# A change to a kernel

A Trainium2 kernel in raw Bass. Each change is traced through the code before it is run; then its result is given, and at the end why.

## The inputs

The reference program's inputs, by name, type and shape:

~~~text
x: float32 [32, 32, 512]
ctx_768: float32 [32, 257, 384]
mask_BxS_bk0: bool [32, 32]
L0_xattn_Wq: float32 [512, 512]
L0_xattn_Wkv: float32 [1024, 384]
L0_attn_Wq: float32 [512, 1024]
L0_attn_bq: float32 [1024]
L0_attn_Wk: float32 [512, 1024]
L0_attn_bk: float32 [1024]
L0_attn_Wv: float32 [512, 1024]
L0_attn_bv: float32 [1024]
L0_attn_Wb: float32 [512, 16]
L0_attn_bb: float32 [16]
L0_attn_Wfd: float32 [512, 16]
L0_attn_bfd: float32 [16]
L0_attn_fast_decay_bias: float32 [16]
L0_attn_Wsd: float32 [512, 16]
L0_attn_bsd: float32 [16]
L0_attn_slow_decay_bias: float32 [16]
L0_attn_Wfg: float32 [512, 16]
L0_attn_bfg: float32 [16]
L0_attn_Wsg: float32 [512, 16]
L0_attn_bsg: float32 [16]
L0_attn_Wg: float32 [512, 1024]
L0_attn_bg: float32 [1024]
L0_attn_onorm_w: float32 [64]
L0_attn_Wo: float32 [1024, 512]
L0_attn_bo: float32 [512]
L0_attn_resonance_flux: float32 []
L0_ffn_router_w: float32 [512, 8]
L0_ffn_gate_proj: float32 [8, 512, 1408]
L0_ffn_up_proj: float32 [8, 512, 1408]
L0_ffn_down_proj: float32 [8, 1408, 512]
~~~

## The kernel

This version passes the check below. Parts that the changes do not touch are left out, as marked.

~~~python
# ... lines 1 to 7 stand in the diff
ACT = mybir.ActivationFunctionType
AX = mybir.AxisListType
P = 128
B, N, C = 32, 32, 512
TOK = B * N
NT = TOK // P
BT = P // N
KC = C // P
# ... lines 16 to 19 left out
H, DK = 16, 64
HC = H * DK // P
HALF = TOK // 2
TH = HALF // P
BH = B // 2
SG = BH * H // P
BS = P // H
# ... lines 27 to 36 stand in the diff
    def link(self, ins):
        self.n += 1
        ins.then_inc(self.sem, 1)
        self.eng.wait_ge(self.sem, self.base + self.n)
# ... lines 41 to 47 stand in the diff
        own, added, res_ready, var_ready, std_ready = sem("own"), sem("added"), sem("res"), sem("varr"), sem("stdr")
        xn_ready, tr_done, copied = sem("xnr"), sem("tr"), sem("cp")
        b = before or {}
        with nc.Block() as block:
            @block.sync
            def _(sp):
# ... lines 54 to 56 left out
            def _(pool):
# ... lines 58 to 60 left out
            def _(dve):
# ... lines 62 to 64 left out
                for t in range(NT):
                    if residual_T is not None:
                        dve.wait_ge(res_ready, t + 1)
                        nc.vector.tensor_tensor(x_nat[:, t, :], x_nat[:, t, :], psum[2 + t % 2], ALU.add).then_inc(added, 1)
                        dve.wait_ge(added, t + 1)
                    ins = nc.vector.bn_stats(stats[:, t, :], x_nat[:, t, :])
# ... lines 71 to 79 left out
                for t in range(NT):
                    nc.vector.tensor_scalar(xn[:, t, :], x_nat[:, t, :], mv[:, t, 0:1], rs[:, t:t + 1],
                                            ALU.subtract, ALU.mult).then_inc(xn_ready, 1)
            @block.scalar
            def _(act):
                act.wait_ge(var_ready, 1)
                nc.scalar.activation(std[:, :], var[:, :], ACT.Sqrt).then_inc(std_ready, 1)
                for t in range(NT):
                    act.wait_ge(tr_done, t + 1)
                    nc.scalar.copy(xnT[:, :, t * P:(t + 1) * P],
                                   psum[t % 2].rearrange("p (k n) -> p k n", k=KC)).then_inc(copied, 1)
            @block.tensor
            def _(pe):
                if "tensor" in b:
                    b["tensor"](pe)
                if residual_T is not None:
                    for t in range(NT):
                        if t >= 2:
                            pe.wait_ge(added, t - 1)
                        for k in range(KC):
                            mm = pe.transpose(psum[2 + t % 2][:, k * P:(k + 1) * P],
                                              residual_T[:, k, t * P:(t + 1) * P], ident[:, :])
                        mm.then_inc(res_ready, 1)
                for t in range(NT):
# ... lines 104 to 106 left out
                    for k in range(KC):
                        mm = pe.transpose(psum[t % 2][:, k * P:(k + 1) * P], xn[:, t, k * P:(k + 1) * P], ident[:, :])
                    mm.then_inc(tr_done, 1)
                if after is not None:
                    pe.wait_ge(copied, NT)
                    after(pe)
# ... lines 113 to 119 stand in the diff
        v_last = sb("v_last", [B, C])
        block_mask = sb("block_mask", [P, HG, N])
        qT = sb("qT", [P, KC, TOK])
        oT = sb("oT", [P, KC, TOK])
        mask_u8 = ctx.enter_context(nc.sbuf_tensor("mask_u8", [P, NT], U8))
        x_in, w_in, consts, vl_done, vl_copied, vl_out = (sem("x_in"), sem("xw_in"), sem("consts"), sem("vl_done"),
                                                          sem("vl_copied"), sem("vl_out"))
        def load(sp):
            sp.dma_start(x_nat[:, :, :], d["x"].rearrange("(t p) c -> p t c", p=P)).then_inc(x_in, 16)
# ... lines 129 to 135 left out
        def constants(pool):
            ones = nc.gpsimd.memset(ident[:, :], 0.0)
            ones.then_inc(consts, 1)
            pool.wait_ge(consts, 1)
            nc.gpsimd.affine_select(out=ident[:, :], in_=ident[:, :], compare_op=ALU.not_equal, fill=1.0, base=0,
# ... lines 141 to 145 left out
        def mask_rows(dve, ch):
            dve.wait_ge(x_in, 32)
            ch.link(nc.vector.tensor_copy(mask_scale[:, :], mask_u8[:, :]))
            ch.link(nc.vector.tensor_scalar(mask_scale[:, :], mask_scale[:, :], DX ** -0.5, None, ALU.mult))
            dve.wait_ge(vl_done, 1)
            nc.vector.tensor_copy(v_last[:, :], ps[7][0:B, :]).then_inc(vl_copied, 1)
        def last_values(pe):
            pe.wait_ge(w_in, 48)
            pe.wait_ge(consts, 2)
            for k in range(KY):
                mm = pe.matmul(ps[7][0:B, :], ctx_last[:, k, :], wkv[:, k, C:2 * C], start=(k == 0), stop=(k == KY - 1))
            mm.then_inc(vl_done, 1)
        layer_norm(nc, "n1_", x_nat, xnT, ident, ps, row_scale=mask_scale[:, :],
                   before={"sync": load, "gpsimd": constants, "vector": mask_rows, "tensor": last_values})
        q_done, q_copied = sem("q_done"), sem("q_copied")
        with nc.Block() as block:
            @block.tensor
            def _(pe):
                for i in range(2 * KC):
                    c, hf = i % KC, i // KC
                    if i >= 4:
                        pe.wait_ge(q_copied, i - 3)
                    for k in range(KC):
                        mm = pe.matmul(ps[i % 4], wq[:, k, c * P:(c + 1) * P], xnT[:, k, hf * HALF:(hf + 1) * HALF],
# ... lines 170 to 172 left out
            def _(dve):
                for i in range(2 * KC):
                    c, hf = i % KC, i // KC
                    dve.wait_ge(q_done, i + 1)
                    nc.vector.tensor_copy(qT[:, c, hf * HALF:(hf + 1) * HALF], ps[i % 4]).then_inc(q_copied, 1)
        attend(nc, d, ps, ident, wkv, block_mask, qT, oT, vl_out)
        layer_norm(nc, "n2_", x_nat, xnT, ident, ps, residual_T=oT)
# ... lines 180 to 186 stand in the diff
        v_tail = [sb(f"v_tail{s}", [1, C]) for s in range(2)]
        q_blocks = [sb(f"q_blocks{s}", [P, KC, HG, N]) for s in range(2)]
        prob = [sb(f"prob{s}", [P, KC, M]) for s in range(2)]
        probT = [sb(f"probT{s}", [P, 2, C]) for s in range(2)]
        probT_tail = [sb(f"probT_tail{s}", [1, C]) for s in range(2)]
# ... lines 192 to 206 left out
        with nc.Block() as block:
            @block.sync
            def _(sp):
# ... lines 210 to 221 left out
            def _(pe):
                def keys_values(b, s, r):
# ... lines 224 to 233 left out
                    for m in range(2):
                        for k in range(KY):
                            mm = pe.matmul(ps[4 + m], ctxT[s][:, k, m * P:(m + 1) * P], wkv[:, k, C:2 * C],
# ... lines 237 to 244 left out
                def apply(b, s, values_ahead):
                    pe.wait_ge(norm_done, b + 1)
                    for m in range(3):
# ... lines 248 to 250 left out
                        bank = [6, 4, 5][m]
# ... lines 252 to 278 left out
            def _(act):
                def step(b, s, r):
                    for c in range(KC):
                        act.wait_ge(k_done, b * KC + c + 1)
                        nc.scalar.copy(kT[s][:, c, :], ps[c][:, 0:M]).then_inc(k_copied, 1)
                    if not (isinstance(b, int) and b < 2):
                        act.wait_ge(o_done, b - 1)
                    for m in range(2):
                        act.wait_ge(v_done, b * 2 + m + 1)
                        nc.scalar.copy(val[s][:, m, :], ps[4 + m]).then_inc(v_copied, 1)
# ... lines 289 to 294 left out
            def _(dve):
# ... lines 296 to 335 left out
                    softmax(i * 2 + 3, 1)
                take(B - 1, 1)
# ... lines 338 to 344 stand in the diff
        g_bias, g_bias2 = sb("g_bias", [NG * H, 1]), sb("g_bias2", [NG * H, 1])
        head_cols = sb("head_cols", [P, HC, H])
# ... lines 347 to 349 left out
        gates = sb("gates", [NG * H, TOK])
        qq = sb("qq", [H, TOK])
# ... lines 352 to 361 left out
        with nc.Block() as block:
            @block.sync
            def _(sp):
# ... lines 365 to 389 left out
            def _(pool):
# ... lines 391 to 399 left out
            def _(pe):
                for hf in range(2):
                    cols = slice(hf * HALF, (hf + 1) * HALF)
                    n = hf * JOBS
                    for part in (0, 1, 3, 2):
                        if hf == 0:
# ... lines 406 to 419 left out
                    if hf:
                        pe.wait_ge(qq_used, hf)
                    for c in range(HC):
                        pe.wait_ge(sq_done, hf * HC + c + 1)
                        pe.matmul(ps[6][0:H, :], head_cols[:, c, :], q_sq[c % 2][:, :],
                                  start=(c == 0), stop=(c == HC - 1)).then_inc(qq_mm, 1)
                    pe.wait_ge(pj_used, (hf + 1) * JOBS)
                    for t in range(hf * TH, (hf + 1) * TH):
                        tc = tile_cols(t)
                        for j in range(PAIRS):
# ... lines 430 to 433 left out
                            bank = [ps[2 + 2 * (m % 2)], ps[3 + 2 * (m % 2)]]
# ... lines 435 to 440 left out
                            elif j < 6:
                                for i in range(4):
                                    for a in range(2):
                                        rows, c = slice(a * DK, (a + 1) * DK), (j - 4) * 4 + i
                                        mm = pe.matmul(bank[a][:, i * P:(i + 1) * P], vT[rows, c, tc], vT[rows, c, tc],
                                                       start=True, stop=True)
                            else:
                                for c in range(HC):
                                    mm = pe.transpose(bank[c // 4][:, (c % 4) * P:(c % 4 + 1) * P], vT[:, c, tc], ident[:, :])
                            mm.then_inc(pair_done, 1)
            def take_pair(eng, copy, a, t, j):
                m = t * PAIRS + j
                eng.wait_ge(pair_done, m + 1)
                bank = ps[2 + 2 * (m % 2) + a]
# ... lines 455 to 457 left out
                if j == 6:
                    copy(v_nat[:, t, a * 512:(a + 1) * 512], bank).then_inc(used, 1)
                    return
                for b in range(BT):
                    rows = slice(b * N, (b + 1) * N)
                    if j < 4:
                        dst = gram[t % 2][rows, 2 * j:2 * j + 2, a, 0:2, :]
                        src = bank.rearrange("p (i e b n) -> p i e b n", i=2, e=2, b=BT)[rows, :, :, b, :]
                    else:
                        dst = gram[t % 2][rows, (j - 4) * 4:(j - 3) * 4, a, 2, :]
                        src = bank.rearrange("p (i b n) -> p i b n", i=4, b=BT)[rows, :, b, :]
                    ins = copy(dst, src)
                ins.then_inc(used, 1)
            @block.vector
            def _(dve):
                dve.wait_ge(w_in[3], 16 * (2 * NG + 2))
                nc.vector.tensor_tensor(g_bias[:, :], g_bias[:, :], g_bias2[:, :], ALU.add).then_inc(bias_done, 1)
                for hf in range(2):
                    for c in range(HC):
                        dve.wait_ge(pj_used, hf * JOBS + HC + c + 1)
                        if hf * HC + c >= 2:
                            dve.wait_ge(qq_mm, hf * HC + c - 1)
                        nc.vector.tensor_tensor(q_sq[c % 2][:, :], kqT[:, c, 1, :], kqT[:, c, 1, :], ALU.mult).then_inc(sq_done, 1)
                    dve.wait_ge(qq_mm, (hf + 1) * HC)
                    nc.vector.tensor_copy(qq[:, hf * HALF:(hf + 1) * HALF], ps[6][0:H, :]).then_inc(qq_used, 1)
                    for t in range(hf * TH, (hf + 1) * TH):
# ... lines 484 to 486 left out
            def _(act):
                for hf in range(2):
                    cols = slice(hf * HALF, (hf + 1) * HALF)
                    if hf:
                        act.wait_ge(pair_done, hf * TH * PAIRS)
                    n = hf * JOBS
# ... lines 493 to 504 left out
                    for t in range(hf * TH, (hf + 1) * TH):
                        for j in range(PAIRS):
                            take_pair(act, nc.scalar.copy, 1, t, j)
# ... lines 508 to 514 stand in the diff
        coef = sb("r_coef", [P, SG, N, 2 * N])
        outw = sb("r_outw", [P, SG, 2 * N, N])
        prod = sb("r_prod", [P, 2 * SG, N, 2 * N])
# ... lines 518 to 522 left out
        blank = sb("r_blank", [P, C]) if hf == 0 else None
# ... lines 524 to 543 left out
        def bc(ap, shape):
            return ap.to_broadcast([P] + shape)
        with nc.Block() as block:
            @block.sync
            def _(sp):
                sp.dma_start(rf[:, :], d["rf"].to_broadcast([P, 1])).then_inc(loaded, 16)
                for s in range(SG):
                    for i in range(BS):
                        b = (hf * SG + s) * BS + i
# ... lines 553 to 557 left out
                if hf == 0:
                    sp.wait_ge(blanked, 1)
                    sp.dma_start(d["x_slots"].rearrange("(s p) c -> p s c", p=P),
                                 blank[:, None, :].to_broadcast([P, TILES, C])).then_inc(blank_out, 16)
# ... lines 562 to 564 left out
                for s in range(SG):
                    seq = slice((hf * SG + s) * P, (hf * SG + s + 1) * P)
# ... lines 567 to 570 left out
            def _(pool):
# ... lines 572 to 596 left out
            def _(act):
# ... lines 598 to 603 left out
            def _(dve):
# ... lines 605 to 639 left out
                tt(cf[:, :, :, 0], beta, kap[:, :, :], ALU.subtract)
                tt(cf[:, :, :, 1], beta, kap[:, :, :], ALU.subtract)
# ... lines 642 to 694 left out
                        link(tt(cd[:, :, :], cap[u][:, :, :], gt[:, :, 1:3, t + 1], ALU.mult))
                        tt(z[:, :, 5:8], n2[:, :, :], c2[:, :, :], ALU.mult)
                        link(tt(phi[:, :, :, 0:w], psi[u][:, :, :, 0:w], bc(cd[:, :, :, None], [SG, 2, w]), ALU.mult))
# ... lines 698 to 704 stand in the diff
        gT = sb("gT", [P, HC, TOK])
        coef = [sb(f"o_coef{s}", [P, H, 2 * N]) for s in range(2)]
        outw = [sb(f"o_outw{s}", [P, BT, HC, N]) for s in range(2)]
# ... lines 708 to 715 left out
        with nc.Block() as block:
            @block.sync
            def _(sp):
# ... lines 719 to 723 left out
                sp.dma_start(bo[:, :], d["bo"].to_broadcast([P, C])).then_inc(w_in, 16)
# ... lines 725 to 737 left out
            def _(pool):
# ... lines 739 to 744 left out
            def _(pe):
                pe.wait_ge(w_in, 96)
                for n in range(2 * HC):
                    c, hf = n % HC, n // HC
                    if n >= 4:
                        pe.wait_ge(g_used, n - 3)
                    for k in range(KC):
                        mm = pe.matmul(ps[n % 4], wg[:, k, c * P:(c + 1) * P], xnT[:, k, hf * HALF:(hf + 1) * HALF],
# ... lines 753 to 789 left out
            def _(act):
                act.wait_ge(w_in, 96)
                for n in range(2 * HC):
                    c, hf = n % HC, n // HC
                    act.wait_ge(g_done, n + 1)
                    nc.scalar.activation(gT[:, c, hf * HALF:(hf + 1) * HALF], ps[n % 4], ACT.Silu, bias=bg[:, c:c + 1]).then_inc(g_used, 1)
                act.wait_ge(consts, 4)
                for t in range(NT):
                    act.wait_ge(u_done, t + 1)
                    for i in range(BT):
                        nc.scalar.copy(u[:, i, :], ps[i]).then_inc(u_copied, 1)
# ... lines 801 to 815 left out
            def _(dve):
                dve.wait_ge(w_in, 96)
                dve.wait_ge(g_used, 2 * HC)
                for t in range(NT):
                    nc.vector.tensor_tensor(x_nat[:, t, :], x_nat[:, t, :], bo[:, :], ALU.add).then_inc(x_bias, 1)
# ... lines 821 to 838 left out
                    nc.vector.tensor_tensor(x_nat[:, t, :], x_nat[:, t, :], ps[2], ALU.add).then_inc(y_used, 1)
def delta_rule(nc, d, ps, ident, x_nat, xnT, xn3):
    with nc.sbuf_tensor("v_nat", [P, NT, H * DK], F32) as v_nat:
        project(nc, d, ps, ident, xnT, v_nat)
        for hf in range(2):
            recurrence(nc, d, hf)
        outputs(nc, d, ps, x_nat, xnT, v_nat)
    layer_norm(nc, "n3_", x_nat, xnT, ident, ps, xn=xn3)
SCRATCH = {"v_last": (B, C), "gram": (TOK, H * 3 * N), "gates": ((NG + 1) * H, TOK),
           "coef": (B * H, N * 2 * N), "outw": (B * H, 2 * N * N),
           "x_slots": (TILES * P, C), "y_slots": (TILES * P, C)}
# ... lines 850 to 856 stand in the diff
        lower8, steps, tile_no = sb("lower8", [P, E, E]), sb("steps", [P, NT]), sb("tile_no", [P, TILES])
        s, best, at_best, first = sb("s", [P, NT, E]), sb("best", [P, NT]), sb("at_best", [P, NT, E]), sb("first", [P, NT])
        tops = [sb(f"top{r}", [P, NT, E]) for r in range(2)]
        chosen, left, e = sb("chosen", [P, NT, E]), sb("left", [P, NT, E]), sb("expd", [P, NT, E])
        total = sb("r_total", [P, NT])
        spread, earlier, count = sb("spread", [P, NT, E, NT]), sb("earlier", [P, NT, E]), sb("count", [P, E])
        over, tiles, cube, start = sb("over", [P, E, NT]), sb("tiles", [P, E]), sb("cube", [P, E, E]), sb("start", [P, E])
        pos, picked = sb("pos", [P, NT, E]), sb("picked", [P, NT, E])
        slot_f, seen, which = sb("slot_f", [P, 2, NT]), sb("seen", [P, TILES, E - 1]), sb("which", [P, TILES])
        changed = sb("changed", [P, TILES])
        w_in, consts, scored, own, shifted, exp_done = sem("rt_in"), sem("rt_consts"), sem("scored"), sem("rt_own"), sem("shifted"), sem("rt_exp")
        counted, ranked, slots_ready, scattered = sem("counted"), sem("ranked"), sem("slots_ready"), sem("scattered")
        wide = lambda ap: ap[:, :, None].to_broadcast([P, NT, E])
        N_CONSTS = 4 + E + NT + (E - 1) + TILES
        with nc.Block() as block:
            @block.sync
            def _(sp):
                sp.dma_start(router[:, :, :], d["router_w"].rearrange("(k p) e -> p k e", p=P)).then_inc(w_in, 16)
            @block.gpsimd
            def _(pool):
# ... lines 877 to 882 left out
                for x in range(E):
                    nc.gpsimd.memset(order[:, x:x + 1], float(E - x)).then_inc(consts, 1)
                for x in range(NT):
                    nc.gpsimd.memset(steps[:, x:x + 1], float(x * P)).then_inc(consts, 1)
                for x in range(1, E):
                    nc.gpsimd.memset(lower8[:, x, 0:x], 1.0).then_inc(consts, 1)
                for x in range(TILES):
                    nc.gpsimd.memset(tile_no[:, x:x + 1], float(x)).then_inc(consts, 1)
                pool.wait_ge(slots_ready, 1)
                for r in range(2):
                    for t in range(NT):
                        nc.gpsimd.indirect_dma_start(
                            out=d["x_slots"], out_offset=bass.IndirectOffsetOnAxis(ap=slot[:, r * NT + t:r * NT + t + 1], axis=0),
                            in_=xn3[:, t, :], in_offset=None).then_inc(scattered, 16)
                pool.wait_ge(scattered, 16 * 2 * NT)
            @block.tensor
            def _(pe):
                pe.wait_ge(w_in, 16)
                for t in range(NT):
                    for k in range(KC):
                        mm = pe.matmul(ps[0][:, t * E:(t + 1) * E], xnT[:, k, t * P:(t + 1) * P], router[:, k, :],
# ... lines 904 to 906 left out
                pe.matmul(ps[1][:, 0:NT * E], before_m[:, :], chosen[:, :, :].rearrange("p t e -> p (t e)"), start=True, stop=False)
                pe.matmul(ps[1][:, 0:NT * E], ones_m[:, :], earlier[:, :, :].rearrange("p t e -> p (t e)"), start=False, stop=True)
                pe.matmul(ps[2][:, 0:E], ones_m[:, :], count[:, :], start=True, stop=True).then_inc(ranked, 1)
            @block.scalar
            def _(act):
# ... lines 912 to 914 left out
            def _(dve):
# ... lines 916 to 919 left out
                link(nc.vector.tensor_copy(s[:, :, :], ps[0][:, 0:NT * E].rearrange("p (t e) -> p t e", e=E)))
                link(nc.vector.tensor_copy(left[:, :, :], s[:, :, :]))
                for rank in range(2):
                    top = tops[rank]
                    link(red(best[:, :], left[:, :, :], AX.X, ALU.max))
                    if rank == 0:
                        tt(e[:, :, :], s[:, :, :], wide(best), ALU.subtract).then_inc(shifted, 1)
                    link(tt(at_best[:, :, :], left[:, :, :], wide(best), ALU.is_equal))
                    link(tt(at_best[:, :, :], at_best[:, :, :], order[:, None, :].to_broadcast([P, NT, E]), ALU.mult))
# ... lines 929 to 933 left out
                link(tt(spread[:, :, :, :], chosen[:, :, :].rearrange("p t e -> p e t")[:, None, :, :].to_broadcast([P, NT, E, NT]),
                        lower8[:, :, None, :].to_broadcast([P, NT, E, NT]), ALU.mult))
# ... lines 936 to 941 left out
                link(tt(weight[:, :, :], e[:, :, :], wide(total), ALU.mult))
                dve.wait_ge(ranked, 1)
                link(tt(over[:, :, :], ps[2][:, 0:E][:, :, None].to_broadcast([P, E, NT]),
                        steps[:, None, :].to_broadcast([P, E, NT]), ALU.is_gt))
                link(red(tiles[:, :], over[:, :, :], AX.X, ALU.add))
                link(tt(cube[:, :, :], tiles[:, None, :].to_broadcast([P, E, E]), lower8[:, :, :], ALU.mult))
                link(red(start[:, :], cube[:, :, :], AX.X, ALU.add))
                link(nc.vector.scalar_tensor_tensor(pos[:, :, :], start[:, None, :].to_broadcast([P, NT, E]), float(P),
                                                    ps[1][:, 0:NT * E].rearrange("p (t e) -> p t e", e=E), ALU.mult, ALU.add))
# ... lines 951 to 953 left out
                nc.vector.tensor_copy(slot[:, :], slot_f[:, :, :].rearrange("p r t -> p (r t)")).then_inc(slots_ready, 1)
                link(tt(seen[:, :, :], start[:, None, 1:E].to_broadcast([P, TILES, E - 1]),
                        tile_no[:, :, None].to_broadcast([P, TILES, E - 1]), ALU.is_le))
                link(red(which[:, :], seen[:, :, :], AX.X, ALU.add))
                nc.vector.tensor_copy(tile_expert[:, 0, :], which[:, :])
                link(tt(changed[:, 1:TILES], which[:, 1:TILES], which[:, 0:TILES - 1], ALU.not_equal))
                link(nc.vector.tensor_copy(tile_expert[:, 1, :], changed[:, :]))
# ... lines 961 to 986 stand in the diff
        STEPS = TILES * NB
        width = lambda b: min(BLK, F - b * BLK)
        group = lambda g: slice(g * 2 * BLK, min((g + 1) * 2 * BLK, F))
        with nc.Block() as block:
            @block.sync
            def _(sp):
                def load_x(s):
                    if s >= 3:
                        sp.wait_ge(x_turned, s - 2)
# ... lines 996 to 1009 stand in the diff
                load_x(0)
                for s in range(TILES):
                    e = sp.value_load(tile_expert[0:1, 0, s:s + 1], min_val=0, max_val=E - 1)
                    fresh = sp.value_load(tile_expert[0:1, 1, s:s + 1], min_val=0, max_val=1)
                    if s + 1 < TILES:
# ... lines 1015 to 1021 left out
                for t in range(NT):
                    sp.wait_ge(summed, 2 * (t + 1))
                    sp.dma_start(out.rearrange("b n c -> (b n) c")[t * P:(t + 1) * P, :], x_nat[:, t, :]).then_inc(stored, 16)
                sp.wait_ge(stored, 16 * NT)
            @block.tensor
            def _(pe):
# ... lines 1028 to 1067 stand in the diff
                    if n < STEPS:
                        gate_up(n)
                    if n >= 2:
                        down(n - 2)
                    if 1 <= n <= STEPS:
                        turn_h(n - 1)
                    if n % NB == 2 and n // NB + 1 < TILES:
                        turn_x(n // NB + 1)
            @block.scalar
# ... lines 1077 to 1083 stand in the diff
                        act.wait_ge(y_out[s % 2], 16 * (s // 2))
# ... lines 1085 to 1091 stand in the diff
                        act.wait_ge(gu_done, n + 1)
                        if n >= 2:
                            act.wait_ge(hid_done, n - 1)
# ... lines 1095 to 1104 stand in the diff
                    for r in range(2):
                        nc.gpsimd.indirect_dma_start(
                            out=yg[r][t][:, :], out_offset=None, in_=d["y_slots"],
# ... lines 1108 to 1113 stand in the diff
                        dve.wait_ge(silu_done, n + 1)
                        if n >= 2:
# ... lines 1116 to 1129 stand in the diff
                        nc.vector.scalar_tensor_tensor(x_nat[:, t, :], yg[r][t][:, :], slot_w[:, r, t:t + 1], x_nat[:, t, :],
                                                       ALU.mult, ALU.add).then_inc(summed, 1)
# ... lines 1132 to 1147 stand in the diff
    from concourse.bass_utils import run_bass_kernel_spmd as run
    a = {k: np.asarray(v) for k, v in inputs.items()}
    lay = np.ascontiguousarray
    arrays = {
        "x": lay(a["x"].reshape(TOK, C)),
# ... lines 1153 to 1164 left out
    arrays["bo"] = lay(a["L0_attn_bo"].reshape(1, C))
# ... lines 1166 to 1169 left out
    d = {k: nc.dram_tensor("in_" + k, v.shape, mybir.dt.from_np(v.dtype), kind="ExternalInput").ap()
         for k, v in arrays.items()}
    for name, shape in SCRATCH.items():
        d[name] = nc.dram_tensor("scratch_" + name, shape, F32, kind="Internal").ap()
    out = nc.dram_tensor("out", (B, N, C), F32, kind="ExternalOutput").ap()
# ... lines 1175 to 1177 left out
~~~

## The check

Each version is built for the chip and then run in the instruction-level simulator with its race detector on. The run must end, and the outputs must be finite and agree with the reference within bounds. A version can fail by a data race, a semaphore race, a deadlock, NaN or inf, wrong values, a read of memory that it has not written, or a refusal by the build. The simulator fills memory that was never written with NaN and refuses most reads of bytes that still belong to an earlier tile.

## Change 1, to the kernel above

~~~diff
--- before.py
+++ after.py
@@ -1,7 +1,8 @@
-from contextlib import ExitStack
+from contextlib import ExitStack, contextmanager
 import concourse.bass as bass
 from concourse import mybir
 F32 = mybir.dt.float32
+F32R = mybir.dt.float32r
 U8 = mybir.dt.uint8
 I32 = mybir.dt.int32
 ALU = mybir.AluOpType
@@ -27,10 +28,19 @@
 E, F = 8, 1408
 FC = F // P
 BLK = 256
+RING = 4
 NB = -(-F // BLK)
 TILES = (2 * TOK + E * (P - 1)) // P
 NG = 5
 EPS = 1e-5
+@contextmanager
+def cleared_semaphores(nc):
+    made = []
+    def sem(name):
+        made.append(nc.alloc_semaphore(name))
+        return made[-1]
+    yield sem
+    nc.clear_and_free_semaphores(made)
 class Chain:
     def __init__(self, eng, sem):
         self.eng, self.sem, self.n, self.base = eng, sem, 0, 0
@@ -41,7 +51,8 @@
 def layer_norm(nc, tag, x_nat, xnT, ident, psum, row_scale=None, residual_T=None, before=None, after=None, xn=None):
     with ExitStack() as ctx:
         sb = lambda name, shape: ctx.enter_context(nc.sbuf_tensor(tag + name, shape, F32))
-        sem = lambda name: ctx.enter_context(nc.semaphore(tag + name))
+        new_sem = ctx.enter_context(cleared_semaphores(nc))
+        sem = lambda name: new_sem(tag + name)
         stats, mv = sb("stats", [P, NT, 6]), sb("mv", [P, NT, 2])
         var, std, rs = sb("var", [P, NT]), sb("std", [P, NT]), sb("rs", [P, NT])
         xn = xn if xn is not None else sb("xn", [P, NT, C])
@@ -113,7 +124,7 @@
 def cross_attention(nc, d, ps, ident, x_nat, xnT, mask_scale):
     with ExitStack() as ctx:
         sb = lambda name, shape: ctx.enter_context(nc.sbuf_tensor(name, shape, F32))
-        sem = lambda name: ctx.enter_context(nc.semaphore(name))
+        sem = ctx.enter_context(cleared_semaphores(nc))
         wq = sb("xa_wq", [P, KC, C])
         wkv = sb("xa_wkv", [P, KY, 2 * C])
         ctx_last = sb("ctx_last", [P, KY, B])
@@ -180,7 +191,7 @@
 def attend(nc, d, ps, ident, wkv, block_mask, qT, oT, vl_out):
     with ExitStack() as ctx:
         sb = lambda name, shape: ctx.enter_context(nc.sbuf_tensor(name, shape, F32))
-        sem = lambda name: ctx.enter_context(nc.semaphore(name))
+        sem = ctx.enter_context(cleared_semaphores(nc))
         ctxT = [sb(f"ctxT{s}", [P, KY, M]) for s in range(2)]
         kT = [sb(f"xkT{s}", [P, KC, M]) for s in range(2)]
         val = [sb(f"xv{s}", [P, 2, C]) for s in range(2)]
@@ -338,7 +349,7 @@
 def project(nc, d, ps, ident, xnT, v_nat):
     with ExitStack() as ctx:
         sb = lambda name, shape: ctx.enter_context(nc.sbuf_tensor(name, shape, F32))
-        sem = lambda name: ctx.enter_context(nc.semaphore(name))
+        sem = ctx.enter_context(cleared_semaphores(nc))
         w = [sb(f"pw{n}", [P, KC, H * DK]) for n in "kqv"]
         bias = sb("p_bias", [P, 3, HC])
         w_gates = sb("w_gates", [P, KC, NG * H])
@@ -508,7 +519,8 @@
 def recurrence(nc, d, hf):
     with ExitStack() as ctx:
         sb = lambda name, shape: ctx.enter_context(nc.sbuf_tensor(f"{name}_{hf}", shape, F32))
-        sem = lambda name: ctx.enter_context(nc.semaphore(f"{name}_{hf}"))
+        new_sem = ctx.enter_context(cleared_semaphores(nc))
+        sem = lambda name: new_sem(f"{name}_{hf}")
         G = sb("r_gram", [P, SG, N, 3, N])
         gt = sb("r_gates", [P, SG, NG + 1, N])
         kk = sb("r_kk", [P, SG, N, N, 2])
@@ -698,7 +710,7 @@
 def outputs(nc, d, ps, x_nat, xnT, v_nat):
     with ExitStack() as ctx:
         sb = lambda name, shape: ctx.enter_context(nc.sbuf_tensor(name, shape, F32))
-        sem = lambda name: ctx.enter_context(nc.semaphore(name))
+        sem = ctx.enter_context(cleared_semaphores(nc))
         wg, wo = sb("wg", [P, KC, H * DK]), sb("wo", [P, HC, C])
         bg, w_norm, bo, eps = sb("bg", [P, HC]), sb("w_norm", [P, 1]), sb("bo", [P, C]), sb("o_eps", [P, 1])
         same_head = sb("same_head", [P, P])
@@ -850,7 +862,7 @@
 def route(nc, d, ps, xnT, xn3, weight, slot, slot_w, tile_expert):
     with ExitStack() as ctx:
         sb = lambda name, shape: ctx.enter_context(nc.sbuf_tensor(name, shape, F32))
-        sem = lambda name: ctx.enter_context(nc.semaphore(name))
+        sem = ctx.enter_context(cleared_semaphores(nc))
         router = sb("router", [P, KC, E])
         order = sb("order", [P, E])
         before_m, ones_m = sb("before_m", [P, P]), sb("ones_m", [P, P])
@@ -961,26 +973,25 @@
                 for r in range(2):
                     link(tt(picked[:, :, :], tops[r][:, :, :], weight[:, :, :], ALU.mult))
                     link(red(slot_w[:, r, :], picked[:, :, :], AX.X, ALU.add))
-def experts(nc, d, ps, ident, x_nat, xn3, xnT, out):
+def experts(nc, d, ps, ident, x_nat, slot, slot_w, tile_expert, out):
     with ExitStack() as ctx:
         sb = lambda name, shape, dt=F32: ctx.enter_context(nc.sbuf_tensor(name, shape, dt))
-        sem = lambda name: ctx.enter_context(nc.semaphore(name))
-        weight = sb("weight", [P, NT, E])
-        slot = sb("slot", [P, 2 * NT], I32)
-        slot_w = sb("slot_w", [P, 2, NT])
-        tile_expert = sb("tile_expert", [P, 2, TILES], I32)
-        route(nc, d, ps, xnT, xn3, weight, slot, slot_w, tile_expert)
+        sem = ctx.enter_context(cleared_semaphores(nc))
         w_gu, w_d = sb("w_gu", [P, KC, 2, F]), sb("w_d", [P, FC, C])
         xs = [sb(f"xs{i}", [P, C]) for i in range(3)]
-        xT = [sb(f"xT{i}", [P, KC, P]) for i in range(2)]
+        xh, xl = ([sb(f"{name}{i}", [P, KC, P], F32R) for i in range(2)] for name in ("xh", "xl"))
+        gh, gl = ([sb(f"{name}{i}", [P, KC, 2, BLK], F32R) for i in range(RING)] for name in ("gh", "gl"))
+        dh, dl = ([sb(f"{name}{i}", [P, BLK // P, C], F32R) for i in range(2)] for name in ("dh", "dl"))
         silu = [sb(f"silu{i}", [P, BLK]) for i in range(2)]
         hid = [sb(f"hid{i}", [P, BLK]) for i in range(2)]
-        hT = [sb(f"hT{i}", [P, BLK // P, P]) for i in range(2)]
+        hh, hl = ([sb(f"{name}{i}", [P, BLK // P, P], F32R) for i in range(2)] for name in ("hh", "hl"))
         y = [sb(f"y{i}", [P, C]) for i in range(2)]
-        yg = [[sb(f"yg{r}_{t}", [P, C]) for t in range(NT)] for r in range(2)]
+        spare = w_gu[:, :, :, :].rearrange("p k a f -> p (k a f)")
+        yg = [[spare[:, (2 * t + r) * C:(2 * t + r + 1) * C] for t in range(NT)] for r in range(2)]
         x_in, gu_in, d_in = [sem(f"xs_in{i}") for i in range(3)], [sem(f"gu_in{g}") for g in range(3)], [sem(f"d_in{g}") for g in range(3)]
-        x_turned, x_ready, gu_done, silu_done, hid_done = sem("x_turned"), sem("x_ready"), sem("gu_done"), sem("silu_done"), sem("hid_done")
-        h_turned, h_ready, d_done, y_ready = sem("h_turned"), sem("h_ready"), sem("d_done"), sem("y_ready")
+        x_turned, xh_done, xl_done, gu_done, silu_done, hid_done = sem("x_turned"), sem("xh_done"), sem("xl_done"), sem("gu_done"), sem("silu_done"), sem("hid_done")
+        h_turned, hh_done, hl_done, d_done, y_ready = sem("h_turned"), sem("hh_done"), sem("hl_done"), sem("d_done"), sem("y_ready")
+        gh_done, gl_done, dh_done, dl_done = sem("gh_done"), sem("gl_done"), sem("dh_done"), sem("dl_done")
         y_out, y_in = [sem(f"y_out{i}") for i in range(2)], [sem(f"y_in{t}") for t in range(NT)]
         summed, stored = sem("summed"), sem("stored")
         GU_BANK, H_BANK, X_BANK, Y_BANK = 0, 3, 5, 6
@@ -996,14 +1007,14 @@
                     sp.dma_start(xs[s % 3][:, :], d["x_slots"][s * P:(s + 1) * P, :]).then_inc(x_in[s % 3], 16)
                 def load_gate_up(s, e, g):
                     if s:
-                        sp.wait_ge(gu_done, (s - 1) * NB + 2 * g + 2)
+                        sp.wait_ge(gl_done, (s - 1) * NB + 2 * g + 2)
                     cols = group(g)
                     for n, src in enumerate(("gate_proj", "up_proj")):
                         sp.dma_start(w_gu[:, :, n, cols],
                                      d[src][bass.ds(e, 1), :, cols].rearrange("a (k p) f -> p (a k) f", p=P), cond=fresh).then_inc(gu_in[g], 16)
                 def load_down(s, e, g):
                     if s:
-                        sp.wait_ge(d_done, (s - 1) * NB + 2 * g + 2)
+                        sp.wait_ge(dl_done, (s - 1) * NB + 2 * g + 2)
                     rows = group(g)
                     sp.dma_start(w_d[:, rows.start // P:rows.stop // P, :],
                                  d["down_proj"][bass.ds(e, 1), rows, :].rearrange("a (c p) n -> p (a c) n", p=P), cond=fresh).then_inc(d_in[g], 16)
@@ -1028,40 +1039,44 @@
                 def turn_x(s):
                     pe.wait_ge(x_in[s % 3], 16 * (s // 3 + 1))
                     if s:
-                        pe.wait_ge(x_ready, s)
+                        pe.wait_ge(xl_done, s)
                     for k in range(KC):
                         mm = pe.transpose(ps[X_BANK][:, k * P:(k + 1) * P], xs[s % 3][:, k * P:(k + 1) * P], ident[:, :])
                     mm.then_inc(x_turned, 1)
                 def gate_up(n):
                     s, b, bw = n // NB, n % NB, width(n % NB)
                     if b == 0:
-                        pe.wait_ge(x_ready, s + 1)
-                    if b % 2 == 0:
-                        pe.wait_ge(gu_in[b // 2], 32 * (s + 1))
+                        pe.wait_ge(xl_done, s + 1)
+                    pe.wait_ge(gl_done, n + 1)
                     if n >= 3:
                         pe.wait_ge(hid_done, n - 2)
+                    bank = ps[GU_BANK + n % 3][:, 0:2 * bw].rearrange("p (a f) -> p a f", a=2)
                     for k in range(KC):
-                        mm = pe.matmul(ps[GU_BANK + n % 3][:, 0:2 * bw].rearrange("p (a f) -> p a f", a=2), xT[s % 2][:, k, :],
-                                       w_gu[:, k, :, b * BLK:b * BLK + bw], start=(k == 0), stop=(k == KC - 1))
+                        hi, lo = gh[n % RING][:, k, :, 0:bw], gl[n % RING][:, k, :, 0:bw]
+                        pe.matmul(bank, xh[s % 2][:, k, :], hi, start=(k == 0), stop=False)
+                        pe.matmul(bank, xh[s % 2][:, k, :], lo, start=False, stop=False)
+                        mm = pe.matmul(bank, xl[s % 2][:, k, :], hi, start=False, stop=(k == KC - 1))
                     mm.then_inc(gu_done, 1)
                 def turn_h(n):
                     pe.wait_ge(hid_done, n + 1)
                     if n >= 2:
-                        pe.wait_ge(h_ready, n - 1)
+                        pe.wait_ge(hl_done, n - 1)
                     for c in range(width(n % NB) // P):
                         mm = pe.transpose(ps[H_BANK + n % 2][:, c * P:(c + 1) * P], hid[n % 2][:, c * P:(c + 1) * P], ident[:, :])
                     mm.then_inc(h_turned, 1)
                 def down(n):
                     s, b = n // NB, n % NB
-                    pe.wait_ge(h_ready, n + 1)
-                    if b % 2 == 0:
-                        pe.wait_ge(d_in[b // 2], 16 * (s + 1))
+                    pe.wait_ge(hl_done, n + 1)
+                    pe.wait_ge(dl_done, n + 1)
                     if b == 0 and s >= 2:
                         pe.wait_ge(y_ready, s - 1)
                     cs = range(width(b) // P)
+                    bank = ps[Y_BANK + s % 2]
                     for c in cs:
-                        mm = pe.matmul(ps[Y_BANK + s % 2], hT[n % 2][:, c, :], w_d[:, b * (BLK // P) + c, :],
-                                       start=(b == 0 and c == 0), stop=(b == NB - 1 and c == cs[-1]))
+                        pe.matmul(bank, hh[n % 2][:, c, :], dh[n % 2][:, c, :], start=(b == 0 and c == 0), stop=False)
+                        pe.matmul(bank, hh[n % 2][:, c, :], dl[n % 2][:, c, :], start=False, stop=False)
+                        mm = pe.matmul(bank, hl[n % 2][:, c, :], dh[n % 2][:, c, :], start=False,
+                                       stop=(b == NB - 1 and c == cs[-1]))
                     mm.then_inc(d_done, 1)
                 turn_x(0)
                 for n in range(STEPS + 2):
@@ -1077,7 +1092,7 @@
             def _(act):
                 def take_x(s):
                     act.wait_ge(x_turned, s + 1)
-                    nc.scalar.copy(xT[s % 2][:, :, :].rearrange("p k n -> p (k n)"), ps[X_BANK]).then_inc(x_ready, 1)
+                    nc.scalar.copy(xh[s % 2][:, :, :].rearrange("p k n -> p (k n)"), ps[X_BANK]).then_inc(xh_done, 1)
                 def store_y(s):
                     act.wait_ge(d_done, (s + 1) * NB)
                     if s >= 2:
@@ -1085,7 +1100,26 @@
                     nc.scalar.copy(y[s % 2][:, :], ps[Y_BANK + s % 2]).then_inc(y_ready, 1)
                     act.wait_ge(y_ready, s + 1)
                     act.dma_start(d["y_slots"][s * P:(s + 1) * P, :], y[s % 2][:, :]).then_inc(y_out[s % 2], 16)
+                def split_gate_up(n):
+                    s, b, bw = n // NB, n % NB, width(n % NB)
+                    if b % 2 == 0:
+                        act.wait_ge(gu_in[b // 2], 32 * (s + 1))
+                    if n >= RING:
+                        act.wait_ge(gu_done, n - RING + 1)
+                    nc.scalar.copy(gh[n % RING][:, :, :, 0:bw].rearrange("p k a f -> p (k a) f"),
+                                   w_gu[:, :, :, b * BLK:b * BLK + bw].rearrange("p k a f -> p (k a) f")).then_inc(gh_done, 1)
+                def split_down(n):
+                    s, b = n // NB, n % NB
+                    cs = width(b) // P
+                    if b % 2 == 0:
+                        act.wait_ge(d_in[b // 2], 16 * (s + 1))
+                    if n >= 2:
+                        act.wait_ge(d_done, n - 1)
+                    nc.scalar.copy(dh[n % 2][:, 0:cs, :], w_d[:, b * (BLK // P):b * (BLK // P) + cs, :]).then_inc(dh_done, 1)
+                split_gate_up(0)
                 take_x(0)
+                split_gate_up(1)
+                split_gate_up(2)
                 for n in range(STEPS + 2):
                     if n < STEPS:
                         bw = width(n % NB)
@@ -1095,10 +1129,31 @@
                         nc.scalar.activation(silu[n % 2][:, 0:bw], ps[GU_BANK + n % 3][:, 0:bw], ACT.Silu).then_inc(silu_done, 1)
                     if n >= 2 and (n - 2) % NB == NB - 1:
                         store_y((n - 2) // NB)
+                    if n + 3 < STEPS:
+                        split_gate_up(n + 3)
+                    if 1 <= n <= STEPS:
+                        m = n - 1
+                        bw = width(m % NB)
+                        act.wait_ge(h_turned, m + 1)
+                        if m >= 2:
+                            act.wait_ge(d_done, m - 1)
+                        nc.scalar.copy(hh[m % 2][:, 0:bw // P, :].rearrange("p c n -> p (c n)"),
+                                       ps[H_BANK + m % 2][:, 0:bw]).then_inc(hh_done, 1)
+                    if n < STEPS:
+                        split_down(n)
                     if n % NB == 2 and n // NB + 1 < TILES:
                         take_x(n // NB + 1)
             @block.gpsimd
             def _(pool):
+                for n in range(STEPS):
+                    b = n % NB
+                    cs = width(b) // P
+                    pool.wait_ge(dh_done, n + 1)
+                    if n >= 2:
+                        pool.wait_ge(d_done, n - 1)
+                    nc.gpsimd.tensor_tensor(dl[n % 2][:, 0:cs, :], w_d[:, b * (BLK // P):b * (BLK // P) + cs, :],
+                                            dh[n % 2][:, 0:cs, :].bitcast(F32), ALU.subtract).then_inc(dl_done, 1)
+                pool.wait_ge(gl_done, STEPS)
                 pool.wait_ge(y_out[0], 16 * ((TILES + 1) // 2))
                 pool.wait_ge(y_out[1], 16 * (TILES // 2))
                 for t in range(NT):
@@ -1108,6 +1163,23 @@
                             in_offset=bass.IndirectOffsetOnAxis(ap=slot[:, r * NT + t:r * NT + t + 1], axis=0)).then_inc(y_in[t], 16)
             @block.vector
             def _(dve):
+                def split_x(s):
+                    dve.wait_ge(xh_done, s + 1)
+                    nc.vector.tensor_tensor(xl[s % 2][:, :, :].rearrange("p k n -> p (k n)"), ps[X_BANK],
+                                            xh[s % 2][:, :, :].rearrange("p k n -> p (k n)").bitcast(F32),
+                                            ALU.subtract).then_inc(xl_done, 1)
+                def split_gate_up(n):
+                    b, bw = n % NB, width(n % NB)
+                    dve.wait_ge(gh_done, n + 1)
+                    if n >= RING:
+                        dve.wait_ge(gu_done, n - RING + 1)
+                    nc.vector.tensor_tensor(gl[n % RING][:, :, :, 0:bw].rearrange("p k a f -> p (k a) f"),
+                                            w_gu[:, :, :, b * BLK:b * BLK + bw].rearrange("p k a f -> p (k a) f"),
+                                            gh[n % RING][:, :, :, 0:bw].rearrange("p k a f -> p (k a) f").bitcast(F32),
+                                            ALU.subtract).then_inc(gl_done, 1)
+                split_gate_up(0)
+                split_x(0)
+                split_gate_up(1)
                 for n in range(STEPS + 1):
                     if n < STEPS:
                         bw = width(n % NB)
@@ -1116,14 +1188,20 @@
                             dve.wait_ge(h_turned, n - 1)
                         nc.vector.tensor_tensor(hid[n % 2][:, 0:bw], silu[n % 2][:, 0:bw], ps[GU_BANK + n % 3][:, bw:2 * bw],
                                                 ALU.mult).then_inc(hid_done, 1)
+                    if n + 2 < STEPS:
+                        split_gate_up(n + 2)
                     if n:
                         m = n - 1
                         bw = width(m % NB)
-                        dve.wait_ge(h_turned, m + 1)
+                        dve.wait_ge(hh_done, m + 1)
                         if m >= 2:
                             dve.wait_ge(d_done, m - 1)
-                        nc.vector.tensor_copy(hT[m % 2][:, 0:bw // P, :].rearrange("p c n -> p (c n)"),
-                                              ps[H_BANK + m % 2][:, 0:bw]).then_inc(h_ready, 1)
+                        nc.vector.tensor_tensor(hl[m % 2][:, 0:bw // P, :].rearrange("p c n -> p (c n)"),
+                                                ps[H_BANK + m % 2][:, 0:bw],
+                                                hh[m % 2][:, 0:bw // P, :].rearrange("p c n -> p (c n)").bitcast(F32),
+                                                ALU.subtract).then_inc(hl_done, 1)
+                    if n % NB == 2 and n // NB + 1 < TILES:
+                        split_x(n // NB + 1)
                 for t in range(NT):
                     dve.wait_ge(y_in[t], 32)
                     for r in range(2):
@@ -1132,16 +1210,20 @@
                         dve.wait_ge(summed, 2 * t + r + 1)
 def perceiver_layer(nc, d, out):
     with ExitStack() as ctx:
-        sb = lambda name, shape: ctx.enter_context(nc.sbuf_tensor(name, shape, F32))
+        sb = lambda name, shape, dt=F32: ctx.enter_context(nc.sbuf_tensor(name, shape, dt))
         ps = [ctx.enter_context(nc.psum_tensor(f"bank{i}", [P, 512], F32))[:, :] for i in range(8)]
         ident = sb("ident", [P, P])
         x_nat = sb("x_nat", [P, NT, C])
-        xnT = sb("xnT", [P, KC, TOK])
         mask_scale = sb("mask_scale", [P, NT])
-        cross_attention(nc, d, ps, ident, x_nat, xnT, mask_scale)
-        xn3 = sb("xn3", [P, NT, C])
-        delta_rule(nc, d, ps, ident, x_nat, xnT, xn3)
-        experts(nc, d, ps, ident, x_nat, xn3, xnT, out)
+        weight = sb("weight", [P, NT, E])
+        slot = sb("slot", [P, 2 * NT], I32)
+        slot_w = sb("slot_w", [P, 2, NT])
+        tile_expert = sb("tile_expert", [P, 2, TILES], I32)
+        with nc.sbuf_tensor("xnT", [P, KC, TOK], F32) as xnT, nc.sbuf_tensor("xn3", [P, NT, C], F32) as xn3:
+            cross_attention(nc, d, ps, ident, x_nat, xnT, mask_scale)
+            delta_rule(nc, d, ps, ident, x_nat, xnT, xn3)
+            route(nc, d, ps, xnT, xn3, weight, slot, slot_w, tile_expert)
+        experts(nc, d, ps, ident, x_nat, slot, slot_w, tile_expert, out)
 def kernel(**inputs):
     import numpy as np
     import concourse.bacc as bacc
~~~

### Trace

1. The diff, hunk by hunk.
- Header: `contextmanager`, `F32R`, `RING = 4`, and `cleared_semaphores`, which allocates by name and clears and frees all at exit.
- `layer_norm`, `cross_attention`, `attend`, `project`, `recurrence`, `outputs`, `route`: the semaphore source changes.
- `experts` allocation: `route` moves out, xT becomes xh/xl, new gh/gl[4], dh/dl[2], hh/hl[2], yg becomes slices of w_gu, new done semaphores.
- SP: weight reload waits move to `gl_done` and `dl_done`.
- PE: three matmuls per former one in `gate_up` and `down`, with new waits.
- ACT: rounding copies to xh, gh, hh, dh.
- Pool: subtraction into dl, and a `gl_done` wait before the gathers.
- DVE: subtractions into xl, gl, hl.
- `perceiver_layer`: weight, slot, slot_w, tile_expert become outer; xnT and xn3 are scoped.

2. Constants. NB = ceil(1408/256) = 6, block 5 is 128 wide. TILES = 3064//128 = 23, STEPS = 138. Weight groups are blocks 0-1, 2-3, 4-5.

3. Space in `experts`, bytes per partition: w_gu 45056, w_d 22528, xs 6144, xh/xl 8192, gh/gl 65536, dh/dl 16384, silu/hid 4096, hh/hl 4096, y 4096. The sum is 176128. Outer: ident 512, x_nat 16384, mask_scale 32, weight 256, slot 64, slot_w 64, tile_expert 184, in all 17496. Total 193624 against about 212992 usable. It fits.

4. Space earlier. xn3 (16384) now lives through `cross_attention`, whose total depends on KY, not printed, so it cannot be formed. In `project` and `recurrence` xn3 was already alive; growth there is 568 bytes. The full totals rest on left-out allocations.

5. Could yg leave w_gu? Sixteen slices of 512 end at 8192 floats; w_gu holds 4·2·1408 = 11264. The largest index is (2·7+1)=15. In bounds.

6. Gate/up ring. ACT at n waits `gu_done, n - RING + 1`. For n = 4 that is 1, so step 0, the last reader of slot 0, is complete. For n = 137 it is 134, step 133, slot 1, and 137 % 4 = 1. Does DVE still read gh of n-4? PE step n-4 waited `gl_done, n + 1` with its own n, so that subtraction ended. DVE's gl write has the same wait. Closed.

7. w_gu reload. `load_gate_up(1, e, 0)` waits gl_done 2. DVE's subtraction n waits `gh_done, n + 1`, so ACT's read also ended. For g = 2, s = 22 the wait is 21·6+6 = 132, steps 0..131. The reads of new data: ACT waits `gu_in[b // 2], 32 * (s + 1)` at even b, DVE through gh_done. Each DMA posts 16 and the two of one group make 32; the next pair is issued only after gl_done shows that ACT passed the previous value, so counts of two rounds cannot mix.

8. w_d. ACT's dh copy waits d_in, Pool's subtraction waits dh_done, and SP waits dl_done, which covers both reads. dh[n % 2] is rewritten after `d_done, n - 1`, step n-2 done; PE had waited dl_done for that step, so Pool's read of dh ended too. Pool reads what ACT wrote with a semaphore, and no Pool instruction reads another Pool output.

9. x. ACT writes xh after x_turned s+1; DVE reads bank 5 only after xh_done, so the two engines are not on one bank at once. PE rewrites bank 5 after `xl_done, s`. xh[s % 2] was last read by tile s-2. `turn_x(s)` stands after step 6(s-1)+2 on PE, and the Trainium skill's TensorE page states that matmuls complete in program order, so those readers are done. Closed.

10. h. ACT reads bank 3 or 4 after `h_turned, m + 1`; DVE reads after hh_done; PE reuses it after `hl_done, n - 1`. hh and hl rewrites wait `d_done, m - 1`, step m-2. GU banks: silu, then hid after silu_done, and PE waits `hid_done, n - 2` before reusing bank n % 3. Closed. Banks 6/7 keep `y_ready, s - 1`.

11. Accumulation flags. Gate/up: start only on the first product at k = 0, stop only on the last at k = 3. Down: start at b = 0, c = 0 on the first product, stop at the last. One group per bank at a time; the down groups of neighbouring tiles use different banks. The products are hi·hi, hi·lo, lo·hi, and the dropped lo·lo is tiny.

12. Deadlock, first trips. ACT: split 0, take_x 0, split 1, split 2. DVE: split 0, split_x 0, split 1. PE turns x 0, then gate_up(0) needs gl_done 1 and xl_done 1: available. ACT silu(0), split 3, split_down(0). DVE hid(0), split 2 with gh_done 3 already issued. PE gate_up(1), turn_h(0), gate_up(2) with gl_done 3: available.

13. Middle trip n. ACT: silu(n) needs gate_up(n); split n+3 needs gu_done n; hh(n-1) needs turn_h(n-1), which needs hid(n-1) and down(n-2). down(n-2) needs hl(n-2) from DVE trip n-1, hh(n-2) from ACT trip n-1, and dl(n-2) from split_down(n-2). split_down(n) needs d_done n-1, the same down(n-2). DVE split n+2 needs gh_done n+3 from ACT trip n-1. Every edge points back. store_y at n = 8 needs d_done 6, down(5), PE trip 7. Fine.

14. Can SP stall this? ACT wants gu_in for tile s group g at trip 6s+2g-3. SP may stand at load_down(s, g-1), needing dl_done 6s-6+2g, from ACT trip 6s+2g-7: earlier. For all gate/up loads first, load_gate_up(s, 2) needs gl_done 6s, DVE trip 6s-3, before ACT wants d_in at trip 6s. Lines 1015 to 1021 are left out, but both natural orders close.

15. Last trips. n = 138: down(136), turn_h(137), hh(137), hl(137). n = 139: down(137), store_y(22). Pool's 138 subtractions end with dl(137), then `gl_done, STEPS` gives 138 splits: the prologues cover 0..2 on ACT and 0..1 on DVE, the loops the rest to 137. y_out counts are 12·16 and 11·16. All met.

16. Gathers into w_gu. PE no longer reads w_gu; ACT and DVE reads and the last loads are behind gl_done 138. Closed by `pool.wait_ge(gl_done, STEPS)`.

17. Operands. GpSimd touches only SBUF. DVE splits take at most one PSUM input. The SBUF pairs start on partition 0. Both operands of every new matmul are F32R, written as F32R by their producers. `(k a)` merges, since the k step is twice the a step.

18. Cleared semaphores. The stack enters the manager first, so the clear comes last, after every Block. Does a DMA still count then? In `experts` y_out, y_in, stored, x_in, gu_in, d_in are all waited to full. `route` waits scattered and w_in. Other functions have left-out lines. How the clear is ordered with the next phase rests on the builder, and the Trainium skill does not say.

19. Scoping. xnT and xn3 end after `route`; its Block contains `pool.wait_ge(scattered, 16 * 2 * NT)`, so the scatter reads finished before w_gu may reuse those bytes. slot, slot_w, tile_expert are written in `route` under the same names passed on.

20. Weighing. No fault was found in the printed lines. The riskiest new access is the gather into w_gu, closed by the gl_done 138 wait. The remaining risk is the semaphore clear and the `cross_attention` space. The forecast is a pass.

Verdict before the run: it passes the check (chance of passing: 77 in 100).

### Result

The version failed with a semaphore race.

~~~text
SemaphoreRace: PE (I-211) increments semaphore 106:q_done from 0 to 1 but is not ordered after Pool (I-204), which cleared it: on hardware the increment may land before that and be discarded.
~~~

## Trying a fix

The message says that PE's increment of 106:q_done, from 0 to 1, is not ordered after Pool's clear I-204. `cleared_semaphores` ends with `nc.clear_and_free_semaphores(made)`. When the "n1_" `layer_norm` returns, Pool clears its semaphores and frees their numbers; `q_done`, allocated next, evidently got a freed one. Its Block lets PE run matmuls and increment while Pool may still be clearing. The Block before the clear orders only earlier work. Step 18 left this order open. A repair can hold every engine after the clear, before a freed number is used. A barrier inside `cleared_semaphores` does so for all its users: `layer_norm`, `cross_attention`, `attend`, `project`, `recurrence`, `outputs`, `route` and `experts` share the slip.

~~~diff
--- before.py
+++ after.py
@@ -42,4 +42,5 @@
     yield sem
     nc.clear_and_free_semaphores(made)
+    nc.all_engine_barrier()
 class Chain:
     def __init__(self, eng, sem):
~~~

Pool reaches the barrier after its clear, and PE passes it only with Pool, so the increment of `q_done` follows the clear; every other reuse is closed alike. The barrier takes no buffer space, changes no count, and stands outside every Block, where all engines meet, so it brings no likely deadlock. What remains is a fault the first one hid: a DMA in left-out lines still counting at a clear, or rounding in the split matmuls. Chance of passing: 82 in 100.

The patched version passed the check.

The pass bears out that the missing order after the clear was the fault; the patched version was not run on a chip. The barrier cures it and keeps the change, giving up only any overlap of a clear with the next phase. "all its users" is too wide: `experts` is the last call in `perceiver_layer`, and no printed phase follows its clear. No run tested the barrier scope by scope.

## Why change 1 failed

The deciding rule is the message's: an increment must be ordered after the clear of its semaphore, or it may be discarded. The Trainium skill's architecture page adds that engines run in parallel and synchronize only through semaphores. Before the change these names came from `nc.semaphore`, with which the kernel passed.

A chip would be harmed by the message's own account: with one of the 8 increments lost, DVE's last `dve.wait_ge(q_done, i + 1)` could never be met, a hang (not run).

The trace in hindsight. Step 18 went wrong. It asked whether everything before the clear had finished, then left the order with the next phase to "the builder", and step 20 forecast a pass. The helper's body is fully printed, and nothing in it follows the clear. In `cross_attention`, `q_done, q_copied = sem("q_done"), sem("q_copied")` follows the `layer_norm` call directly, and PE's `pe.wait_ge(q_copied, i - 3)` starts only at `i >= 4`. No printed line of the failing version orders Pool's clear before PE's first increment; the patched version adds one in the helper.

Step 18's remark that the clear comes "last, after every Block" was true of one scope but ignored that scopes follow one another.

Step 13 also has a slip: `store_y` of tile 0 falls at n = 7, since `(n - 2) % NB == NB - 1` holds for n - 2 = 5, not at n = 8. The no-deadlock finding is unaffected.

To carry over. When a change clears and frees semaphores between phases, check both sides of the clear: the first increment of a reused number on every other engine needs a barrier or a wait after the clear, as well as the old users being finished before it.
